# A change to a kernel

A Trainium2 kernel in raw Bass. Each change is traced through the code before it is run; then its result is given, and at the end why.

## The inputs

From the reference program:

~~~python
kernel_name = 'mk_prb_d1_jaxref_r4_92fa31'
~~~

The reference program's inputs, by name, type and shape:

~~~text
L0_attn_x: float32 [2, 1024, 512]
L0_attn_Wq: float32 [512, 512]
L0_attn_Wk: float32 [512, 512]
L0_attn_Wv: float32 [512, 512]
L0_attn_Wo: float32 [512, 512]
L0_ffn_router_weight: float32 [8, 512]
L0_ffn_e_score_correction_bias: float32 [8]
L0_ffn_gate_w: float32 [8, 352, 512]
L0_ffn_up_w: float32 [8, 352, 512]
L0_ffn_down_w: float32 [8, 512, 352]
L0_ffn_shared_gate_w: float32 [704, 512]
L0_ffn_shared_up_w: float32 [704, 512]
L0_ffn_shared_down_w: float32 [512, 704]
~~~

## The kernel

This version passes the check below. Parts that the changes do not touch are left out, as marked.

~~~python
import concourse.bass as bass
from concourse import mybir
from contextlib import ExitStack
F32 = mybir.dt.float32
F32R = mybir.dt.float32r
BF16 = mybir.dt.bfloat16
I32 = mybir.dt.int32
ALU = mybir.AluOpType
ACT = mybir.ActivationFunctionType
AX = mybir.AxisListType
B, S, D = 2, 1024, 512
T = B * S
H, DK = 16, 32
P = 128
NT = T // P
KC = D // P
# ... lines 17 to 23 left out
NORM_SLOTS, YS = 4, 4
# ... lines 25 to 28 left out
SCALE = DK ** -0.5
MASKED = -1e30
def wait(eng, sem, value):
    if not (isinstance(value, int) and value <= 0):
        eng.wait_ge(sem, value)
def pipeline(eng, count, unroll, stages, back=0):
    deepest = max(lag for lag, _ in stages)
    first = max(1, -(-(deepest + back) // unroll))
    last = count // unroll
    def step(i, c):
        for lag, stage in stages:
            turn, at = divmod(c - lag, unroll)
            if isinstance(i, int):
                if 0 <= unroll * (i + turn) + at < count:
                    stage(i + turn, at)
            else:
                stage(i + turn, at)
    for i in range(min(first, last)):
        for c in range(unroll):
            step(i, c)
    if last > first:
        with eng.Fori(first, last) as i:
            for c in range(unroll):
                step(i, c)
    for c in range(count - unroll * last + deepest):
        step(last + c // unroll, c % unroll)
# ... lines 55 to 61 stand in the diff
    xt_dram = nc.dram_tensor("xt_blocks", [NTB, P, 2, KC, TBW], F32, kind="Internal").ap()
    with ExitStack() as ctx:
        ident = ctx.enter_context(nc.sbuf_tensor("ident", [P, P], F32))
        slot_of = ctx.enter_context(nc.sbuf_tensor("slot_of", [P, NT, 2], I32))
# ... lines 66 to 68 left out
        work = ctx.enter_context(nc.sbuf_tensor("work", [P, NT, D], F32))
        r_hi = ctx.enter_context(nc.sbuf_tensor("r_hi", [P, KC, E], F32R))
        r_lo = ctx.enter_context(nc.sbuf_tensor("r_lo", [P, KC, E], F32R))
        def counters(name, n):
            return [ctx.enter_context(nc.semaphore(f"{name}{k}")) for k in range(n)]
        v_stored = counters("v_stored", NORM_SLOTS)
# ... lines 75 to 84 left out
        with ExitStack() as shared_ctx:
            shared_w = [tuple(shared_ctx.enter_context(nc.sbuf_tensor(name + part, shape, F32R))
                              for part in ("_hi", "_lo"))
                        for name, shape in (("sg", [P, KC, F]), ("su", [P, KC, F]),
                                            ("sd", [P, len(FCH), D]))]
            chosen, weight, earlier_of = [
                shared_ctx.enter_context(nc.sbuf_tensor(name, [P, NT, E], F32))
                for name in ("chosen", "weight", "earlier_of")]
            count_of = shared_ctx.enter_context(nc.sbuf_tensor("count_of", [P, 1, E], F32))
            with nc.sbuf_tensor("xt_hi", [P, KC, T], F32R) as xt_hi, \
                    nc.sbuf_tensor("xt_lo", [P, KC, T], F32R) as xt_lo:
                norm_phase(nc, x, wv, xt_hi, xt_lo, ident, v_dram, xn_dram, out, work, v_stored,
                           xn_stored, zeros_stored, router, r_hi, r_lo, passed)
                project_phase(nc, wqk, r_hi, r_lo, bias, xt_hi, xt_lo, ident, chosen, weight,
                              earlier_of, count_of, shared_w, sgate, sup, sdown, qk_hi, qk_lo, work,
                              v_stored + xn_stored, zeros_stored, qk_stored, xt_dram, xt_stored,
                              slot_table, slots_dram)
            attend_phase(nc, x, ident, qk_hi, qk_lo, v_dram, row_dram, xt_dram, shared_w, sgate,
                         sup, sdown, chosen, weight, earlier_of, count_of, slot_of, entry,
                         slot_table, expert_of, slots_dram, out, work, qk_stored, xt_stored)
        with nc.sbuf_tensor("gu_sb", [P, E * KC, 2 * F], F32) as gu_sb, \
                nc.sbuf_tensor("d_sb", [P, E * len(FCH), D], F32) as d_sb, \
                nc.sbuf_tensor("y_tile", [P, YS, D], F32) as y_tile:
            out_phase(nc, wo, gate, up, down, ident, work, gu_sb, d_sb, out, y_tile, y_stored,
                      slot_table, rows, rows_ready, xn_dram, gathered, passed, expert_loaded)
            routed_phase(nc, gate, up, down, ident, gu_sb, d_sb, slot_table, expert_of, xn_dram,
                         work, out, y_stored, rows, rows_ready, gathered, passed, expert_loaded,
                         experts_ready)
def allocator(nc, ctx):
    def sbuf(name, shape, dt=F32):
        return ctx.enter_context(nc.sbuf_tensor(name, shape, dt))
    def psum(name, shape):
        return ctx.enter_context(nc.psum_tensor(name, shape, F32))
    def sem(name):
        return ctx.enter_context(nc.semaphore(name))
# ... lines 120 to 129 left out
def norm_phase(nc, x, wv, xt_hi, xt_lo, ident, v_dram, xn_dram, out, work, v_stored,
               xn_stored, zeros_stored, router, r_hi, r_lo, passed):
    with ExitStack() as ctx:
        sbuf, psum, sem = allocator(nc, ctx)
        U = NORM_SLOTS
        x_tile = sbuf("x_tile", [P, U, D])
        stats = sbuf("stats", [P, U, 6])
        moments = sbuf("moments", [P, U, 2])
# ... lines 138 to 144 stand in the diff
        tile_lo = sbuf("tile_lo", [P, U, KC, P], F32R)
        wv_raw = sbuf("wv_raw", [P, KC, D])
# ... lines 147 to 154 stand in the diff
        hi_saved = sem("hi_saved")
        lo_saved = sem("lo_saved")
        wv_loaded = sem("wv_loaded")
# ... lines 158 to 166 left out
        xn_ready = sem("xn_ready")
        transposed = sem("transposed")
        hi_ready = sem("hi_ready")
# ... lines 170 to 177 stand in the diff
            def _(sp):
                def load(i, c):
                    t = U * i + c
# ... lines 181 to 183 left out
                    sp.dma_start(x_tile[:, c, :], x[bass.ds(t * P, P), :]).then_inc(x_loaded[c], 16)
                def store_xn(i, c):
                    t = U * i + c
                    wait(sp, xn_ready, t + 1)
# ... lines 188 to 203 stand in the diff
                pool.wait_ge(ident_zeroed, 1)
                nc.gpsimd.affine_select(out=ident[:, :], in_=ident[:, :], compare_op=ALU.not_equal,
                                        fill=1.0, base=0, pattern=[[-1, P]],
                                        channel_multiplier=1).then_inc(ident_ready, 1)
            @block.vector
            def _(dve):
# ... lines 210 to 217 left out
                def add_eps(i, c):
# ... lines 219 to 226 left out
                def scale(i, c):
# ... lines 228 to 231 left out
                    nc.vector.tensor_scalar(xn[:, c, :], x_tile[:, c, :], moments[:, c, 0:1],
                                            rstd[:, c:c + 1], ALU.subtract,
                                            ALU.mult).then_inc(xn_ready, 1)
                def lo(i, c):
# ... lines 236 to 239 left out
                    nc.vector.tensor_tensor(tile_lo[:, c], ps_t[c][:, :, :], tile_hi[:, c].bitcast(F32),
                                            ALU.subtract).then_inc(lo_ready, 1)
                def save_lo(i, c):
                    t = U * i + c
# ... lines 244 to 256 stand in the diff
                        dve.wait_ge(wv_hi_ready, 1)
                        nc.vector.tensor_tensor(wv_lo[:, :, :], wv_raw[:, :, :],
                                                wv_hi[:, :, :].bitcast(F32),
# ... lines 260 to 266 stand in the diff
            @block.scalar
            def _(act):
                def split_wv(i, c):
                    if isinstance(i, int) and i == 0 and c == 0:
                        act.wait_ge(wv_loaded, 16)
                        nc.scalar.activation(wv_hi[:, :, :], wv_raw[:, :, :],
                                             ACT.Copy).then_inc(wv_hi_ready, 1)
                def root(i, c):
# ... lines 275 to 278 left out
                def hi(i, c):
# ... lines 280 to 282 left out
                    wait(act, hi_saved, t - U + 1)
                    nc.scalar.activation(tile_hi[:, c], ps_t[c][:, :, :], ACT.Copy).then_inc(hi_ready, 1)
                def save_hi(i, c):
                    t = U * i + c
# ... lines 287 to 300 stand in the diff
            def _(pe):
                pe.wait_ge(ident_ready, 1)
                def transpose(i, c):
                    t = U * i + c
# ... lines 305 to 307 left out
                        last = nc.tensor.transpose(ps_t[c][:, k, :], xn[:, c, k * P:(k + 1) * P],
                                                   ident[:, :])
                    last.then_inc(transposed, 1)
# ... lines 311 to 317 stand in the diff
                            last = nc.tensor.matmul(ps_v[c][:, :], a[:, c, k, :], b[:, k, :],
                                                    start=(n == 0), stop=(n == 3 * KC - 1))
                            n += 1
# ... lines 321 to 325 left out
                pipeline(pe, NT, U, [(0, transpose), (1, first_multiply)])
def project_phase(nc, wqk, r_hi, r_lo, bias, xt_hi, xt_lo, ident, chosen, weight, earlier_of, count_of,
                  shared_w, sgate, sup, sdown, qk_hi, qk_lo, work, norm_stored, zeros_stored,
                  qk_stored, xt_dram, xt_stored, slot_table, slots_dram):
    with ExitStack() as ctx:
        sbuf, psum, sem = allocator(nc, ctx)
        U = 2
        CH = 2 * D // P
# ... lines 334 to 336 left out
        stage_hi, stage_lo = [
            work[:, n * NT // 2:(n + 1) * NT // 2, :].bitcast(F32R).rearrange(
# ... lines 339 to 342 left out
        sd_raw = sbuf("sd_raw", [P, len(FCH), D])
# ... lines 344 to 382 left out
        with nc.Block() as block:
            @block.sync
            def _(sp):
                sp.dma_start(bias_b[:, 0, :], bias.rearrange("(a e) -> a e", a=1).broadcast_to([P, E])).then_inc(bias_loaded, 16)
                def load(i, c):
                    t = U * i + c
                    wait(sp, w_lo_ready, t - U + 1)
                    sp.dma_start(w_raw[:, c], wqk[bass.ds(t, 1)].rearrange("a p k m -> (a p) k m")
                                 ).then_inc(w_loaded[c], 16)
                def store(i, c):
                    t = U * i + c
                    wait(sp, q_lo_ready, NTB * (t + 1))
                    sp.dma_start(qk_hi[bass.ds(t * P, P), :], stage_hi[:, c].bitcast(F32)).then_inc(stored[c], 16)
                    sp.dma_start(qk_lo[bass.ds(t * P, P), :], stage_lo[:, c].bitcast(F32)).then_inc(stored[c], 16)
# ... lines 397 to 417 left out
                pipeline(sp, CH, U, [(0, load), (0, store_xt), (1, load_shared), (0, store_pads), (2, store)],
                         back=CH)
# ... lines 420 to 422 left out
            def _(act):
                def copy_logits(n):
                    act.wait_ge(logits_done, n + 1)
                    nc.scalar.activation(logits_t[:, n * TBW:(n + 1) * TBW], ps_r[0:E, :],
                                         ACT.Copy).then_inc(logits_copied, 1)
                def split(i, c):
# ... lines 429 to 431 left out
                    nc.scalar.activation(w_hi[:, c], w_raw[:, c], ACT.Copy).then_inc(w_hi_ready, 1)
                def evacuate(i, c):
# ... lines 434 to 439 left out
                    for n in range(NTB):
                        wait(act, q_done, NTB * t + n + 1)
                        nc.scalar.activation(stage_hi[:, c, n * TBW:(n + 1) * TBW], ps_q[n][:, :],
                                             ACT.Copy).then_inc(q_hi_ready, 1)
# ... lines 444 to 449 left out
                pipeline(act, CH, U, [(0, split), (1, evacuate)], back=CH)
            @block.tensor
            def _(pe):
# ... lines 453 to 500 left out
                pipeline(pe, CH, U, [(0, multiply), (0, ranks)], back=CH)
            @block.gpsimd
            def _(pool):
# ... lines 504 to 514 left out
                steps = [0]
                def then(instruction):
                    steps[0] += 1
                    instruction.then_inc(routing, 1)
                    pool.wait_ge(routing, steps[0])
                def top2(value, n, flag):
                    then(nc.gpsimd.memset(rank[:, :, 0:n], 0.0))
                    for e in range(n):
                        then(nc.gpsimd.tensor_tensor(
                            lead[:, :, 0:n], value[:, :, e:e + 1].broadcast_to([P, NT, n]),
                            value[:, :, 0:n], ALU.subtract))
# ... lines 526 to 548 left out
                for n, (raw, (hi, lo)) in enumerate(zip((sg_raw, su_raw), shared_w)):
                    nc.gpsimd.tensor_copy(hi[:, :, :], raw[:, :, :]).then_inc(shared_split, 1)
                    pool.wait_ge(shared_split, 2 * n + 1)
                    nc.gpsimd.tensor_tensor(lo[:, :, :], raw[:, :, :], hi[:, :, :].bitcast(F32),
                                            ALU.subtract).then_inc(shared_split, 1)
                hi, lo = shared_w[2]
                for n, part in ((2, (slice(0, P), slice(0, 2))), (3, (slice(0, w), slice(2, 3)))):
                    at = (*part, slice(0, D))
                    nc.gpsimd.tensor_copy(hi[at], sd_raw[at]).then_inc(shared_split, 1)
                    pool.wait_ge(shared_split, 2 * n + 1)
                    nc.gpsimd.tensor_tensor(lo[at], sd_raw[at], hi[at].bitcast(F32),
                                            ALU.subtract).then_inc(shared_split, 1)
            @block.vector
            def _(dve):
                def split(i, c):
                    t = U * i + c
                    wait(dve, w_hi_ready, t + 1)
                    nc.vector.tensor_tensor(w_lo[:, c], w_raw[:, c], w_hi[:, c].bitcast(F32),
                                            ALU.subtract).then_inc(w_lo_ready, 1)
                def evacuate(i, c):
# ... lines 569 to 571 left out
                    for n in range(NTB):
                        cols = slice(n * TBW, (n + 1) * TBW)
                        wait(dve, q_hi_ready, NTB * t + n + 1)
                        nc.vector.tensor_tensor(stage_lo[:, c, cols], ps_q[n][:, :],
                                                stage_hi[:, c, cols].bitcast(F32),
                                                ALU.subtract).then_inc(q_lo_ready, 1)
                steps = [0]
                def then(instruction):
                    steps[0] += 1
                    instruction.then_inc(weighing, 1)
                    dve.wait_ge(weighing, steps[0])
# ... lines 583 to 599 left out
                pipeline(dve, CH, U, [(0, split), (1, evacuate), (0, weigh), (0, take_ranks)],
                         back=CH)
# ... lines 602 to 616 left out
def attend_phase(nc, x, ident, q_hi, q_lo, v_dram, row_dram, xt_dram, shared_w, sgate, sup, sdown,
                 chosen, weight, earlier_of, count_of, slot_of, entry, slot_table, expert_of,
                 slots_dram, out, attended, qk_stored, xt_stored):
    HS = 4
    NB = 12
    HEADS = B * H
    STEPS = HEADS * NB
    QT = S // P
    ROWS = 3 * DK
    VW = 2 * DK + 2
# ... lines 627 to 631 left out
    AHEAD = 2 * NB
    LO_DVE = [4, 8]
    LO_POOL = [n for n in range(NB) if n not in LO_DVE]
    EXP, HI, LO, VALUE = AHEAD, AHEAD + 1, AHEAD + 2, AHEAD + 6
# ... lines 636 to 655 left out
    def step_cost(s):
# ... lines 657 to 660 left out
        if 0 <= s - AHEAD < STEPS:
            n = (s - AHEAD) % NB
# ... lines 663 to 668 left out
    FILL = fill_counts([step_cost(s) for s in range(ALL)], UNITS * PER_UNIT, 12, STEPS + AHEAD, 228.0)
# ... lines 670 to 685 left out
    def head_after(step):
        return max(0, -(-(step - (AHEAD + NB - 1) + 1) // NB) + HS)
# ... lines 688 to 690 left out
                    for k in range(1, NF)]
    DOWN_RAW_AT = [3, 4, 5]
    with ExitStack() as ctx:
# ... lines 694 to 699 stand in the diff
        causal = sbuf("causal", [P, TBW])
        maxima = sbuf("maxima", [P, HS, QT + 4])
        row_stage = sbuf("row_stage", [QT, HS, P], F32R)
# ... lines 703 to 708 left out
        o_part = sbuf("o_part", [P, 4, DK])
        o_sum = sbuf("o_sum", [P, 4, DK])
# ... lines 711 to 714 left out
        d_raw = sbuf("d_raw", [P, NF, D])
# ... lines 716 to 720 left out
        y_acc = sbuf("y_acc", [P, 4, D])
# ... lines 722 to 730 left out
        before = sbuf("before", [P, NT, E])
# ... lines 732 to 735 left out
        ps_o = psum("ps_o", [P, TBW])
        ps_x = psum("ps_x", [P, TBW])
        ps_ot = ps_x[:, 0:4 * VW].rearrange("p (q w) -> p q w", q=4)
# ... lines 739 to 745 stand in the diff
        consts_zeroed = sem("consts_zeroed")
        m_done = sem("m_done")
        m_read = sem("m_read")
# ... lines 749 to 756 left out
        pv_done = sem("pv_done")
# ... lines 758 to 782 left out
        def steps(stages):
            for s in range(ALL):
                for lag, stage in stages:
                    if 0 <= s - lag < STEPS:
                        stage(s - lag)
        with nc.Block() as block:
            @block.sync
            def _(sp):
                def load_head(g):
                    c, h, b = g % HS, g // B, g % B
                    wait(sp, s_done, NB * (g - HS + 1))
                    if g % (B * P // DK) == 0:
                        for chunk in (h * DK // P, (D + h * DK) // P):
# ... lines 796 to 798 left out
                    for n, (q_src, k_src) in enumerate(((q_hi, q_hi), (q_hi, q_lo), (q_lo, q_hi))):
                        at = slice(n * DK, (n + 1) * DK)
                        sp.dma_start(qs[at, c, :].bitcast(F32), q_src[h * DK:(h + 1) * DK, cols]
                                     ).then_inc(head_loaded[c], 16)
                        sp.dma_start(ks[at, c, :].bitcast(F32),
# ... lines 804 to 813 stand in the diff
                    sp.dma_start(xt[:, :, :, :].bitcast(F32), xt_dram[unit % NTB]
                                 ).then_inc(xt_loaded, 16)
                def token_rows(unit, q):
                    t = 4 * (unit % NTB) + q
# ... lines 818 to 838 left out
                for g in range(HEADS + 4):
                    if g < HEADS:
                        load_head(g)
                    if g == HEADS // 2:
# ... lines 843 to 846 left out
                    for unit in range(UNITS):
                        if g == XT_AT[unit]:
                            load_xt(unit)
                        if unit and g == ACC_AT[unit]:
# ... lines 851 to 858 stand in the diff
                        if g == DOWN_RAW_AT[k]:
                            load_shared_down(k)
                store_acc(UNITS - 1)
# ... lines 862 to 864 left out
            def _(pool):
# ... lines 866 to 881 left out
                def place():
# ... lines 883 to 895 left out
                    then(nc.gpsimd.tensor_tensor(
# ... lines 897 to 899 left out
                        ALU.subtract))
# ... lines 901 to 913 left out
                    then(nc.gpsimd.tensor_tensor(started[:, :, :], tile_no[:, :, :]
                                                 .broadcast_to([P, NST, E]),
                                                 first_tile[:, :, :].broadcast_to([P, NST, E]),
                                                 ALU.subtract))
# ... lines 918 to 949 left out
                    for n in (1, 0):
# ... lines 951 to 956 left out
                        if n:
                            placed()
                            then(nc.gpsimd.tensor_tensor(before[:, :, :], chosen[:, :, :],
                                                         before[:, :, :], ALU.subtract))
# ... lines 961 to 967 left out
                    for t in range(NT):
                        for k in range(2):
                            nc.gpsimd.indirect_dma_start(
                                slots_dram, bass.IndirectOffsetOnAxis(slot_of[:, t, k:k + 1], 0),
# ... lines 972 to 989 left out
                def lo(s):
                    n = s % NB
                    if n in LO_POOL:
                        first, w = span(n)
                        wait(pool, hi_ready, s + 1)
                        wait(pool, pv_done, s - NPL + 1)
                        nc.gpsimd.tensor_tensor(prob_lo[:, s % NPL, 0:w], prob[:, s % NP, 0:w],
# ... lines 997 to 1005 stand in the diff
            def _(act):
                def row(s):
                    if s % NB != 0:
                        return
                    g, c = s // NB, s // NB % HS
                    act.wait_ge(row_turned, g + 1)
                    wait(act, row_saved, 16 * (g - HS + 1))
                    nc.scalar.activation(row_stage[:, c, :], ps_row[0:QT, :], ACT.Copy,
                                         scale=-1.0).then_inc(row_ready, 1)
                    act.wait_ge(row_ready, g + 1)
                    act.dma_start(row_dram[g:g + 1, :].rearrange("a (t q) -> (a t) q", t=QT),
                                  row_stage[:, c, :].bitcast(F32)).then_inc(row_saved, 16)
                def load_row(s):
                    if s % NB != 0:
                        return
                    g, c = s // NB, s // NB % HS
# ... lines 1022 to 1031 left out
                def hi(s):
                    first, w = span(s % NB)
                    act.wait_ge(exp_done, s + 1)
                    wait(act, pv_done, s - NPH + 1)
                    nc.scalar.activation(prob_hi[:, s % NPH, 0:w], prob[:, s % NP, 0:w],
                                         ACT.Copy).then_inc(hi_ready, 1)
                def copy_o(s):
# ... lines 1039 to 1041 left out
                    act.wait_ge(pv_done, s + 1)
                    wait(act, o_turned, o - 1)
                    nc.scalar.activation(o_copy[:, o % 2, :], ps_o[0:VW, :],
                                         ACT.Copy).then_inc(o_copied, 1)
# ... lines 1046 to 1052 left out
                def hidden_hi(s):
                    for n in HIDDEN_HI_AT.get(s, ()):
# ... lines 1055 to 1057 left out
                        nc.scalar.activation(hid_hi[0:w, n % NF, :], hid[0:w, :],
                                             ACT.Copy).then_inc(hid_hi_ready, 1)
                def split_shared(s):
                    for k in SPLIT_AT.get(s, ()):
# ... lines 1062 to 1064 left out
                        for n, w_hi in enumerate((sg_hi, su_hi)):
                            nc.scalar.activation(w_hi[:, :, f0:f0 + w], gu_raw[:, n, :, 0:w],
                                                 ACT.Copy).then_inc(gu_hi_ready, 1)
                    for k in DOWN_SPLIT_AT.get(s, ()):
# ... lines 1069 to 1071 left out
                        nc.scalar.activation(sd_hi[0:w, k, :], d_raw[0:w, k, :],
                                             ACT.Copy).then_inc(d_hi_ready, 1)
                for s in range(ALL):
                    for lag, stage in ((COPY, copy_o), (EXP, exp), (ROW + 1, row), (HI, hi),
# ... lines 1076 to 1082 left out
            def _(dve):
                def maximum(s):
                    g, c = s // NB, s // NB % HS
                    t, k0, w = PIECES[s % NB]
                    dve.wait_ge(m_done, s + 1)
                    if s % NB == 0:
                        wait(dve, row_turned, g - HS + 1)
# ... lines 1090 to 1095 left out
                    else:
                        nc.vector.reduce_max(maxima[:, c, QT + t - 4:QT + t - 3],
                                             ps_m[s % NM][:, 0:w], AX.X).then_inc(m_read, 1)
                    if s % NB == NB - 1:
                        dve.wait_ge(m_read, s + 1)
                        nc.vector.tensor_tensor(maxima[:, c, 4:QT], maxima[:, c, 4:QT],
                                                maxima[:, c, QT:QT + 4],
                                                ALU.max).then_inc(max_ready, 1)
                def lo(s):
# ... lines 1105 to 1109 left out
                    wait(dve, pv_done, s - NPL + 1)
                    nc.vector.tensor_tensor(prob_lo[:, s % NPL, 0:w], prob[:, s % NP, 0:w],
                                            prob_hi[:, s % NPH, 0:w].bitcast(F32),
                                            ALU.subtract).then_inc(lo_dve, 1)
                def normalize(s):
# ... lines 1115 to 1120 left out
                    if o == 0:
                        for stored in qk_stored:
                            dve.wait_ge(stored, 32 * (2 * D // P // len(qk_stored)))
                    nc.vector.reciprocal(o_inv[:, :, :], ps_ot[:, :, 2 * DK:2 * DK + 1]).then_inc(normalizing, 1)
                    nc.vector.tensor_copy(o_part[:, :, :], ps_ot[:, :, DK:2 * DK]).then_inc(normalizing, 1)
                def weigh_o(s):
# ... lines 1127 to 1130 left out
                    h, b = g // B, g % B
                    o = 2 * g + half
                    dve.wait_ge(normalizing, 3 * o + 2)
                    nc.vector.tensor_tensor(o_sum[:, :, :], ps_ot[:, :, 0:DK], o_part[:, :, :],
                                            ALU.add).then_inc(normalizing, 1)
                    dve.wait_ge(normalizing, 3 * o + 3)
                    tiles = slice(b * QT + 4 * half, b * QT + 4 * half + 4)
                    nc.vector.tensor_tensor(attended[:, tiles, h * DK:(h + 1) * DK], o_sum[:, :, :],
                                            o_inv[:, :, :].broadcast_to([P, 4, DK]),
# ... lines 1140 to 1157 left out
                def hidden_lo(s):
                    for n in HIDDEN_LO_AT.get(s, ()):
                        w = FCH[n % NF][1]
                        dve.wait_ge(hid_hi_ready, n + 1)
                        nc.vector.tensor_tensor(hid_lo[0:w, n % NF, :], hid[0:w, :],
                                                hid_hi[0:w, n % NF, :].bitcast(F32),
                                                ALU.subtract).then_inc(hid_lo_ready, 1)
# ... lines 1165 to 1171 left out
                def split_shared(s):
                    for k in SPLIT_AT.get(s - 1, ()):
                        f0, w = FCH[k]
                        for n, (w_hi, w_lo) in enumerate(((sg_hi, sg_lo), (su_hi, su_lo))):
                            dve.wait_ge(gu_hi_ready, 2 * k + n + 1)
                            nc.vector.tensor_tensor(w_lo[:, :, f0:f0 + w], gu_raw[:, n, :, 0:w],
                                                    w_hi[:, :, f0:f0 + w].bitcast(F32),
                                                    ALU.subtract).then_inc(gu_lo_ready, 1)
                    for k in DOWN_SPLIT_AT.get(s - 1, ()):
                        f0, w = FCH[k]
                        dve.wait_ge(d_hi_ready, k + 1)
                        nc.vector.tensor_tensor(sd_lo[0:w, k, :], d_raw[0:w, k, :],
                                                sd_hi[0:w, k, :].bitcast(F32),
                                                ALU.subtract).then_inc(d_lo_ready, 1)
                nc.vector.memset(ks[ROWS:ROWS + 1, :, :].bitcast(F32), 1.0).then_inc(consts_ready, 1)
                nc.vector.memset(vs[:, :, :, 2 * DK:].bitcast(F32), 1.0).then_inc(consts_ready, 1)
                for s in range(ALL):
# ... lines 1189 to 1192 left out
                    for lag, stage in ((NORM, normalize), (0, maximum), (LO, lo),
# ... lines 1194 to 1198 left out
            def _(pe):
                turned = {"rows": 0, "outputs": 0}
                def maximum(s):
                    g, c = s // NB, s // NB % HS
                    t, k0, w = PIECES[s % NB]
                    if s % NB == 0:
                        pe.wait_ge(head_loaded[c], 96 * (g // HS + 1))
# ... lines 1206 to 1209 left out
                def turn_row(s):
                    if s % NB != 0:
                        return
                    g, c = s // NB, s // NB % HS
# ... lines 1214 to 1216 left out
                    nc.tensor.transpose(ps_row[0:QT, :], maxima[:, c, 0:QT],
                                        ident[:, :]).then_inc(row_turned, 1)
                    turned["rows"] += 1
                def score(s):
                    g, c = s // NB, s // NB % HS
# ... lines 1222 to 1236 left out
                def value(s):
                    g, c = s // NB, s // NB % HS
                    n = s % NB
# ... lines 1240 to 1246 stand in the diff
                        wait(pe, lo_pool, count(LO_POOL, s))
                    else:
                        wait(pe, lo_dve, count(LO_DVE, s))
                    into = ps_o[0:VW, first:first + w]
                    nc.tensor.matmul(into, vs[:, c, kt, :], prob_hi[:, s % NPH, 0:w],
                                     start=n in STARTS, stop=False)
                    nc.tensor.matmul(into, vs[:, c, kt, :], prob_lo[:, s % NPL, 0:w], start=False,
                                     stop=n in ENDS).then_inc(pv_done, 1)
# ... lines 1255 to 1320 left out
                for s in range(ALL):
                    if 0 <= s - AHEAD < STEPS:
                        score(s - AHEAD)
# ... lines 1324 to 1333 left out
def out_phase(nc, wo, gate, up, down, ident, attended, gu_sb, d_sb, out, y_tile, y_stored,
              slot_table, rows, rows_ready, xn_dram, gathered, passed, expert_loaded):
    with ExitStack() as ctx:
        sbuf, psum, sem = allocator(nc, ctx)
        U = YS
        R = 2
        wo_raw = d_sb[:, E * len(FCH) - KC:, :]
        wo_hi = sbuf("wo_hi", [P, KC, D], F32R)
        wo_lo = sbuf("wo_lo", [P, KC, D], F32R)
        a_tile = sbuf("a_tile", [P, R, D])
# ... lines 1344 to 1346 left out
        ps_y = [psum(f"ps_ay{n}", [P, D]) for n in range(R)]
# ... lines 1348 to 1357 left out
        with nc.Block() as block:
            @block.sync
            def _(sp):
                for k in range(KC):
                    sp.dma_start(wo_raw[:, k, :], wo[:, k, :]).then_inc(wo_loaded[k], 16)
                def load(i, c):
                    t = U * i + c
                    wait(sp, y_stored[c], 16 * i)
                    sp.dma_start(y_tile[:, c, :], out[bass.ds(t * P, P), :]).then_inc(x_loaded[c], 16)
                def store(i, c):
                    t = U * i + c
                    wait(sp, added, t + 1)
                    sp.dma_start(out[bass.ds(t * P, P), :], y_tile[:, c, :]).then_inc(y_stored[c], 16)
# ... lines 1371 to 1375 left out
                pipeline(sp, NT, U, [(0, load), (0, first_experts), (2, store)], back=NT)
            @block.gpsimd
            def _(pool):
                pool.wait_ge(rows_ready, GS)
                for j in range(GS):
                    pool.wait_ge(tile_ready, j + 1)
                    pool.sem_inc(passed, 1)
                    nc.gpsimd.indirect_dma_start(
                        attended[:, j, :], None, xn_dram,
                        bass.IndirectOffsetOnAxis(rows[:, j:j + 1], 0)).then_inc(gathered[j], 16)
            @block.scalar
            def _(act):
                def hi(i, c):
# ... lines 1389 to 1391 left out
                    nc.scalar.activation(a_hi[:, c % R], ps_t[c % R][:, :, :], ACT.Copy).then_inc(hi_ready, 1)
                def split_wo(i, c):
                    if isinstance(i, int) and i == 0 and c == 0:
                        for k in range(KC):
                            act.wait_ge(wo_loaded[k], 16)
                            nc.scalar.activation(wo_hi[:, k, :], wo_raw[:, k, :],
                                                 ACT.Copy).then_inc(wo_hi_ready, 1)
                pipeline(act, NT, U, [(0, hi), (0, split_wo)])
            @block.vector
            def _(dve):
# ... lines 1402 to 1404 left out
                def copy(i, c):
                    t = U * i + c
                    wait(dve, turned, t - R + 1)
                    nc.vector.tensor_copy(a_tile[:, c % R, :], attended[:, bass.ds(t, 1), :]
                                          .rearrange("p a d -> p (a d)")).then_inc(tile_ready, 1)
                def lo(i, c):
                    t = U * i + c
                    wait(dve, hi_ready, t + 1)
                    nc.vector.tensor_tensor(a_lo[:, c % R], ps_t[c % R][:, :, :],
                                            a_hi[:, c % R].bitcast(F32),
                                            ALU.subtract).then_inc(lo_ready, 1)
# ... lines 1416 to 1421 left out
                def split_wo(i, c):
                    if isinstance(i, int) and i == 0 and c == 0:
                        for k in range(KC):
                            dve.wait_ge(wo_hi_ready, k + 1)
                            nc.vector.tensor_tensor(wo_lo[:, k, :], wo_raw[:, k, :],
                                                    wo_hi[:, k, :].bitcast(F32),
                                                    ALU.subtract).then_inc(wo_lo_ready, 1)
                pipeline(dve, NT, U, [(0, copy), (1, lo), (1, split_wo), (2, add)])
            @block.tensor
            def _(pe):
# ... lines 1432 to 1452 left out
                pipeline(pe, NT, U, [(0, turn), (1, multiply)])
def routed_phase(nc, gate, up, down, ident, gu_sb, d_sb, slot_table, expert_of, xn_dram, work, out,
                 y_stored, rows, rows_ready, gathered, passed, expert_loaded, experts_ready):
    with ExitStack() as ctx:
        sbuf, psum, sem = allocator(nc, ctx)
        U = ROW_SLOTS
        R = GS
        NF = len(FCH)
        xg = work[:, 0:R, :]
        y = work[:, R:2 * R, :]
# ... lines 1463 to 1466 left out
        units = work[:, 3 * R:4 * R, :].rearrange("p a d -> p (a d)")
        silu, hid = [units[:, n * HR * F:(n + 1) * HR * F].rearrange("p (u f) -> p u f", u=HR)
                     for n in range(2)]
        hid_t = work[:, 2 * R:2 * R + HR, 0:NF * P].rearrange("p u (k t) -> p u k t", k=NF)
# ... lines 1471 to 1476 left out
        ps_y = [psum(f"ps_ry{n}", [P, D]) for n in range(2)]
# ... lines 1478 to 1490 left out
        def expert(eng, j):
            return eng.value_load(expert_of[0:1, bass.ds(j, 1)], min_val=0, max_val=E - 1)
        def chunk(e, k):
            return gu_sb[:, bass.ds(e * KC + k, 1), :].rearrange("p a f -> p (a f)")
        with nc.Block() as block:
# ... lines 1496 to 1504 left out
            def _(pool):
                def gather(i, c):
# ... lines 1507 to 1512 left out
                    nc.gpsimd.indirect_dma_start(
                        xg[:, c % R, :], None, xn_dram,
                        bass.IndirectOffsetOnAxis(rows[:, c:c + 1], 0)).then_inc(gathered[c % R], 16)
                def scatter(i, c):
# ... lines 1517 to 1523 left out
                    nc.gpsimd.indirect_dma_start(
                        out, bass.IndirectOffsetOnAxis(rows[:, c:c + 1], 0), y[:, c % R, :], None,
                        compute_op=ALU.add).then_inc(scattered, 16)
                pipeline(pool, NST, U, [(0, gather), (3, scatter)])
                pool.wait_ge(scattered, 16 * NST)
            @block.scalar
            def _(act):
                def turn_x(i, c):
# ... lines 1532 to 1534 left out
                    nc.scalar.activation(xg_hi[:, c % X], ps_t[:, :, :], ACT.Copy
                                         ).then_inc(x_hi_ready, 1)
                def weights_hi(i, c, ks):
# ... lines 1538 to 1540 left out
                    for k in ks:
                        wait(act, w_used, KC * j + k - KC + 1)
                        nc.scalar.activation(w_hi[:, k, :], chunk(e, k), ACT.Copy
# ... lines 1544 to 1554 left out
                pipeline(act, NST, U, [(0, turn_x), (0, first_chunks), (1, gate_unit), (0, last_chunk)],
                         back=R)
            @block.vector
            def _(dve):
                def row_numbers(i, c):
# ... lines 1560 to 1563 left out
                    nc.vector.tensor_copy(rows[:, c:c + 1],
                                          slot_table[:, bass.ds(j, 1), 0].bitcast(I32)
# ... lines 1566 to 1579 left out
                def weigh(i, c):
# ... lines 1581 to 1583 left out
                    nc.vector.tensor_scalar(y[:, c % R, :], ps_y[c % 2][:, :],
                                            slot_table[:, bass.ds(j, 1), 1], None,
                                            ALU.mult).then_inc(y_ready, 1)
                def x_lo(i, c):
                    j = U * i + c
                    wait(dve, x_hi_ready, j + 1)
                    nc.vector.tensor_tensor(xg_lo[:, c % X], ps_t[:, :, :], xg_hi[:, c % X].bitcast(F32),
                                            ALU.subtract).then_inc(x_lo_ready, 1)
                def weights_lo(i, c, ks):
                    j = U * i + c
                    e = expert(dve, j)
                    for k in ks:
                        wait(dve, w_hi_ready, KC * j + k + 1)
                        nc.vector.tensor_tensor(w_lo[:, k, :], chunk(e, k),
                                                w_hi[:, k, :].bitcast(F32),
                                                ALU.subtract).then_inc(w_lo_ready, 1)
# ... lines 1600 to 1689 left out
~~~

## The check

Each version is built for the chip and then run in the instruction-level simulator with its race detector on. The run must end, and the outputs must be finite and agree with the reference within bounds. A version can fail by a data race, a semaphore race, a deadlock, NaN or inf, wrong values, a read of memory that it has not written, or a refusal by the build. The simulator fills memory that was never written with NaN and refuses most reads of bytes that still belong to an earlier tile.

## Change 1, to the kernel above

~~~diff
--- before.py
+++ after.py
@@ -55,7 +55,7 @@
 def moe_attention_kernel(nc, x, wqk, wv, wo, router, bias, gate, up, down, sgate, sup, sdown, out):
     qk_hi = nc.dram_tensor("qk_hi", [2 * D, T], F32, kind="Internal").ap()
     qk_lo = nc.dram_tensor("qk_lo", [2 * D, T], F32, kind="Internal").ap()
-    v_dram = nc.dram_tensor("v_rows", [P, NT, H, 2 * DK], F32, kind="Internal").ap()
+    v_dram = nc.dram_tensor("v_rows", [P, NT, H, DK], F32, kind="Internal").ap()
     row_dram = nc.dram_tensor("max_rows", [2 * H, S], F32, kind="Internal").ap()
     xn_dram = nc.dram_tensor("xn_rows", [T + P, D], F32, kind="Internal").ap()
     slots_dram = nc.dram_tensor("slots", [NSLOT, 2], F32, kind="Internal").ap()
@@ -138,7 +138,7 @@
         var_eps = sbuf("var_eps", [P, U])
         std = sbuf("std", [P, U])
         rstd = sbuf("rstd", [P, U])
-        v_rows = U * H * 2 * DK // D
+        v_rows = U * H * DK // D
         xn = work[:, v_rows:v_rows + U, :]
         zeros = work[:, v_rows + U, :]
         tile_hi = sbuf("tile_hi", [P, U, KC, P], F32R)
@@ -147,8 +147,7 @@
         r_raw = sbuf("r_raw", [P, KC, E])
         wv_hi = sbuf("wv_hi", [P, KC, D], F32R)
         wv_lo = sbuf("wv_lo", [P, KC, D], F32R)
-        v_stage = work[:, 0:v_rows, :].bitcast(F32R).rearrange(
-            "p (u a) (h d) -> p u (a h) d", u=U, d=2 * DK)
+        v_stage = work[:, 0:v_rows, :]
         ps_t = [psum(f"ps_t{n}", [P, KC, P]) for n in range(U)]
         ps_v = [psum(f"ps_v{n}", [P, D]) for n in range(U)]
         x_loaded = [sem(f"x_loaded{n}") for n in range(U)]
@@ -170,8 +169,7 @@
         lo_ready = sem("lo_ready")
         v_done = sem("v_done")
         r_loaded = sem("r_loaded")
-        v_hi_ready = sem("v_hi_ready")
-        v_lo_ready = sem("v_lo_ready")
+        v_ready = sem("v_ready")
         zeros_ready = sem("zeros_ready")
         with nc.Block() as block:
             @block.sync
@@ -188,16 +186,17 @@
                     sp.dma_start(xn_dram[bass.ds(t * P, P), :], xn[:, c, :]).then_inc(xn_stored[c], 16)
                 def store_v(i, c):
                     t = U * i + c
-                    wait(sp, v_lo_ready, t + 1)
-                    sp.dma_start(v_dram[:, bass.ds(t, 1)].rearrange("p a h d -> p (a h) d"),
-                                 v_stage[:, c].bitcast(F32)).then_inc(v_stored[c], 16)
+                    wait(sp, v_ready, t + 1)
+                    sp.dma_start(v_dram[:, bass.ds(t, 1)].rearrange("p a h d -> p (a h d)"),
+                                 v_stage[:, c, :]).then_inc(v_stored[c], 16)
                 def store_zeros(i, c):
                     if isinstance(i, int) and i == 1 and c == 0:
                         sp.wait_ge(zeros_ready, 1)
                         sp.dma_start(xn_dram[T:, :], zeros).then_inc(zeros_stored, 16)
                         sp.dma_start(out[T:, :], zeros).then_inc(zeros_stored, 16)
                         sp.dma_start(r_raw[:, :, :], router).then_inc(r_loaded, 16)
-                pipeline(sp, NT, U, [(0, load), (0, store_zeros), (3, store_xn), (5, store_v)])
+                pipeline(sp, NT, U, [(0, load), (0, store_zeros), (3, store_xn), (4, store_v)],
+                         back=NT)
             @block.gpsimd
             def _(pool):
                 nc.gpsimd.memset(ident[:, :], 0.0).then_inc(ident_zeroed, 1)
@@ -244,13 +243,6 @@
                     wait(dve, lo_ready, t + 1)
                     nc.vector.tensor_copy(xt_lo[:, :, bass.ds(t * P, P)], tile_lo[:, c]
                                           ).then_inc(lo_saved, 1)
-                def v_lo(i, c):
-                    t = U * i + c
-                    wait(dve, v_hi_ready, t + 1)
-                    v = v_stage[:, c]
-                    nc.vector.tensor_tensor(v[:, :, DK:], ps_v[c][:, :].rearrange("p (h d) -> p h d", h=H),
-                                            v[:, :, 0:DK].bitcast(F32),
-                                            ALU.subtract).then_inc(v_lo_ready, 1)
                 nc.vector.memset(zeros, 0.0).then_inc(zeros_ready, 1)
                 def split_wv(i, c):
                     if isinstance(i, int) and i == 0 and c == 0:
@@ -260,7 +252,7 @@
                                                 ALU.subtract).then_inc(wv_lo_ready, 1)
                 pipeline(dve, NT, U, [
                     (1, invert), (0, statistics), (1, scale), (2, lo), (0, mean_and_variance),
-                    (2, split_wv), (4, v_lo), (0, add_eps), (2, save_lo)], back=U)
+                    (2, split_wv), (0, add_eps), (2, save_lo)], back=U)
                 dve.wait_ge(wv_hi_ready, 2)
                 nc.vector.tensor_tensor(r_lo[:, :, :], r_raw[:, :, :], r_hi[:, :, :].bitcast(F32),
                                         ALU.subtract).then_inc(wv_lo_ready, 1)
@@ -287,14 +279,12 @@
                     wait(act, hi_ready, t + 1)
                     nc.scalar.activation(xt_hi[:, :, bass.ds(t * P, P)], tile_hi[:, c],
                                          ACT.Copy).then_inc(hi_saved, 1)
-                def v_hi(i, c):
+                def save_v(i, c):
                     t = U * i + c
                     wait(act, v_done, t + 1)
                     wait(act, v_stored[c], 16 * i)
-                    nc.scalar.activation(v_stage[:, c, :, 0:DK],
-                                         ps_v[c][:, :].rearrange("p (h d) -> p h d", h=H),
-                                         ACT.Copy).then_inc(v_hi_ready, 1)
-                pipeline(act, NT, U, [(0, root), (1, hi), (1, split_wv), (1, save_hi), (3, v_hi)])
+                    nc.scalar.activation(v_stage[:, c, :], ps_v[c][:, :], ACT.Copy).then_inc(v_ready, 1)
+                pipeline(act, NT, U, [(0, root), (1, hi), (1, split_wv), (1, save_hi), (3, save_v)])
                 act.wait_ge(r_loaded, 16)
                 nc.scalar.activation(r_hi[:, :, :], r_raw[:, :, :], ACT.Copy).then_inc(wv_hi_ready, 1)
             @block.tensor
@@ -311,7 +301,7 @@
                 def multiply(i, c):
                     t = U * i + c
                     wait(pe, lo_ready, t + 1)
-                    wait(pe, v_lo_ready, t - U + 1)
+                    wait(pe, v_ready, t - U + 1)
                     n = 0
                     for k in range(KC):
                         for a, b in ((tile_hi, wv_hi), (tile_hi, wv_lo), (tile_lo, wv_hi)):
@@ -694,6 +684,7 @@
         sbuf, psum, sem = allocator(nc, ctx)
         qs = sbuf("qs", [P, HS, S], F32R)
         ks = sbuf("ks", [P, HS, S], F32R)
+        v_raw = sbuf("v_raw", [P, QT, DK])
         vs = sbuf("vs", [P, HS, QT, VW], F32R)
         late = sbuf("late", [P, P], F32R)
         eye = sbuf("eye", [P, P], F32R)
@@ -739,7 +730,8 @@
         ps_row = ps_x[:, TBW - P:]
         ps_f = [psum(f"ps_f{n}", [P, TBW]) for n in range(2)]
         head_loaded = [sem(f"head_loaded{n}") for n in range(HS)]
-        values_loaded = [sem(f"values_loaded{n}") for n in range(HS)]
+        values_loaded = sem("values_loaded")
+        values_split = sem("values_split")
         row_saved = sem("row_saved")
         row_loaded = [sem(f"row_loaded{n}") for n in range(2)]
         consts_ready = sem("consts_ready")
@@ -804,10 +796,10 @@
                                      k_src[D + h * DK:D + (h + 1) * DK, cols]
                                      ).then_inc(head_loaded[c], 16)
                 def load_values(g):
-                    c, h, b = g % HS, g // B, g % B
-                    wait(sp, pv_done, NB * (g - HS + 1))
-                    sp.dma_start(vs[:, c, :, 0:2 * DK].bitcast(F32),
-                                 v_dram[:, b * QT:(b + 1) * QT, h, :]).then_inc(values_loaded[c], 16)
+                    h, b = g // B, g % B
+                    wait(sp, values_split, 2 * g)
+                    sp.dma_start(v_raw[:, :, :], v_dram[:, b * QT:(b + 1) * QT, h]
+                                 ).then_inc(values_loaded, 16)
                 def load_xt(unit):
                     wait(sp, up_done, NF * unit)
                     sp.wait_ge(xt_stored, 32 * NTB)
@@ -851,8 +843,8 @@
                             store_acc(unit - 1)
                         if g == ACC_AT[unit]:
                             load_base(unit)
-                    if 0 < g <= HEADS:
-                        load_values(g - 1)
+                    if 2 <= g < HEADS + 2:
+                        load_values(g - 2)
                     for k in range(NF):
                         if g == RAW_AT[k]:
                             load_gate_up(k)
@@ -997,9 +989,21 @@
                                                 prob_hi[:, s % NPH, 0:w].bitcast(F32),
                                                 ALU.subtract).then_inc(lo_pool, 1)
                     next(placing_steps, None)
+                def split_values(s):
+                    g, c = s // NB, s // NB % HS
+                    if s % NB == 0:
+                        pool.wait_ge(values_loaded, 16 * (g + 1))
+                        wait(pool, pv_done, NB * (g - HS + 1))
+                        nc.gpsimd.tensor_copy(vs[:, c, :, 0:DK], v_raw[:, :, :]
+                                              ).then_inc(values_split, 1)
+                    if s % NB == 1:
+                        pool.wait_ge(values_split, 2 * g + 1)
+                        nc.gpsimd.tensor_tensor(vs[:, c, :, DK:2 * DK], v_raw[:, :, :],
+                                                vs[:, c, :, 0:DK].bitcast(F32),
+                                                ALU.subtract).then_inc(values_split, 1)
                 for _ in range(48):
                     next(placing_steps, None)
-                steps([(LO, lo)])
+                steps([(LO, lo), (AHEAD, split_values)])
                 for _ in placing_steps:
                     pass
             @block.scalar
@@ -1240,7 +1244,7 @@
                     qb, kt = BLOCKS[n]
                     first, w = span(n)
                     if n == 0:
-                        pe.wait_ge(values_loaded[c], 16 * (g // HS + 1))
+                        pe.wait_ge(values_split, 2 * (g + 1))
                     if n in STARTS:
                         wait(pe, o_copied, 2 * g + qb)
                     if n in LO_POOL:
~~~

### Trace

1. Hunks in order.
 - `v_dram` shrinks to [128, 16, 16, 32].
 - `v_rows` becomes 4·16·32/512 = 4, moving `xn` and `zeros` within `work`.
 - `v_stage` becomes plain F32 `work[:, 0:4, :]`.
 - `v_hi_ready` and `v_lo_ready` become `v_ready`.
 - `store_v` has lag 4 and the SP pipeline gains `back=NT`.
 - DVE loses `v_lo`; ACT's `v_hi` becomes `save_v`; PE waits on `v_ready`.
 - In attend: new `v_raw` [128, 8, 32]; `values_loaded` is one semaphore; `values_split` is new. SP loads `v_raw` one head later, Pool splits it into `vs`, and PE waits on `values_split`.

2. Do the new places in `work` overlap? `v_stage` takes slots 0..3, `xn` 4..7, `zeros` 8, out of 16. They are disjoint. `save_v` copies `ps_v[c]` [128, 512] F32 to `v_stage[:, c, :]` [128, 512]. The store's DRAM side, "p a h d -> p (a h d)", is 1·16·32 = 512 contiguous elements. Shapes agree, and ACT may read PSUM.

3. `work` is reused in project: `stage_hi` is slots 0..7 and `stage_lo` is 8..15. `xn` has moved from the lo half to the hi half, written by ACT. Does ACT wait for the xn stores before writing? `project_phase` receives `v_stored + xn_stored` as one list `norm_stored`, plus `zeros_stored`. The waits themselves fall in left-out lines (434-439). DVE's `stage_lo` write follows `wait(dve, q_hi_ready, NTB * t + n + 1)`, so it inherits whatever ACT waited for. The joined list suggests both sets are waited at one place; the printed lines neither prove nor contradict it. The store counts are still 4 per slot, so 64.

4. SP pipeline by hand. deepest 4, back 16, unroll 4: first = 5, last = 4, so all four turns are Python integers and no `Fori` is built; the tail runs 4 more steps with i = 4. `store_zeros` fires once, at i = 1, c = 0. Step 4 does load(4), zeros, store_xn(1), store_v(0). Step 19 does store_v(15). Every tile is stored.

5. Does the shorter lag deadlock? At SP step t, `wait(sp, v_ready, t + 1)` for tile t-4 needs `save_v(t-4)`, at ACT step t-1. Before it, ACT issues root(t-1) and hi(t-2), which need x tiles up to t-1, already loaded by SP. `save_v` itself waits `v_stored[c]` at 16·i, the store of t-8, issued at SP step t-4. For t = 4, 8, 19 all prerequisites precede. The wv load lies in a left-out part; it would have to come after the load of step 4 to matter.

6. PE: `wait(pe, v_ready, t - U + 1)` holds multiply(t) until ACT has emptied the same `ps_v[c]` of tile t-4. DVE no longer touches `ps_v`, so the bank is shared by PE and ACT only, ordered by `v_done` one way and `v_ready` the other.

7. Did the removed `v_lo` carry another order? `tile_hi[c]` and `tile_lo[c]` may be rewritten only after multiply(t-4). ACT issues hi(t) at step t+1, after `save_v(t-3)` at step t, which waits `v_done` t-2; that covers t-4. DVE's lo(t) waits `hi_ready` t+1, which follows. So the order is kept without `v_lo`.

8. DVE pipeline: deepest is now 2, back 4, first = 2, last = 4. The loop covers turns 2 and 3; two tail steps finish lag-2 stages for tiles 14 and 15. `split_wv` still meets integer i = 0 at step 2. Nothing is lost.

9. Attend load: `v_dram[:, b * QT:(b + 1) * QT, h]` is [128, 8, 32], matching `v_raw`. Element order (partition, tile, channel) matches `vs[:, c, kt, :]`. Heads: g runs 2..33, so load_values(0)..(31). The loop runs to 35, so all 32 are issued.

10. Is `v_raw` overwritten early? load_values(g) waits `values_split` 2g. Each head adds 2 (copy, subtract), so the last reader of head g-1 has completed. For g = 0 the wait is skipped; g = 15 needs 30; g = 31 needs 62. Only one values DMA is in flight, because load(g) follows split(g-1), which waited for load(g-1). Thus the warning about two DMAs sharing one semaphore does not bite `16 * (g + 1)`.

11. Pool split. The copy runs at Pool step 12g+24, the subtract at 12g+25, the latter after `pool.wait_ge(values_split, 2 * g + 1)`. Operands are SBUF only: F32 in, F32R out, or F32 and a bitcast F32R to F32R. No PSUM is touched. The write into `vs[:, c]` waits `pv_done` 12·(g-3), all value matmuls of head g-4: 12 for g = 4, 336 for g = 31.

12. PE reads `vs` after `values_split` ≥ 2(g+1): 2 for head 0, 64 for head 31. Columns 64 and 65 still come from the DVE memset of `vs[:, :, :, 2 * DK:]`, untouched by the split. All increments of `values_split` come from Pool in an enforced order, so no wait can be met by others.

13. Deadlock round SP, Pool and PE? Value of head g starts at PE step 12g+30; the split needs Pool step 12g+25, whose `lo` is s = 12g-1, needing ACT's hi of step 12g+24. Those precede. SP issues load_values(g) in iteration g+2, after load_head(g+2), which waits `s_done` 12(g-1), scored at step 12g+11: earlier than the split. The extra wait on split(g-1), Pool step 12g+13, comes before head g+3 is needed at step 12g+36. For g = 0, 15 and 31 the margins are alike.

14. Other SP waits now stand before a load Pool needs at step 12g+24. `head_after` gives an iteration G with step ≤ 12G-14, while Pool needs that iteration's values at 12G. If those positions come from it, they close. The block at `g == HEADS // 2` is left out, so its waits are unseen; values(14) behind it are needed at Pool step 192.

15. Space: `v_raw` adds 8·32·4 = 1024 bytes per partition; the total cannot be formed. Semaphores in attend fall from 4 to 2 for values.

16. Weighing: no certain fault is found. The riskiest new access is Pool's write into `vs` from the single `v_raw`, closed by `wait(pool, pv_done, NB * (g - HS + 1))` and `wait(sp, values_split, 2 * g)`. Among the unseen points are ACT's first wait in project, SBUF room, and SP's block at head 16. The forecast is a pass.

Verdict before the run: it passes the check (chance of passing: 82 in 100).

### Result

The version passed the check. It also gave the right result on a Trainium2 chip.

## Why change 1 passed

A near version deadlocked:

~~~text
DeadlockException: Deadlock detected!
simulate(): machine quiescent with 7 timeline(s) still parked — deadlock:
  The program has branches, so an instruction said to be still to come may never run.
  Core 0: ACT is stuck at I-628 (Activation, kernel.py:288): r_loaded (Sem147) is 0 and must be >= 16. Nothing found on this core adds to it.
  Core 0: PL is stuck at I-829 (EventSemaphore, just before kernel.py:493): barrier_Pool_Activation_PE_DVE_SP_gather (Sem96) is 2 and must be >= 4. ACT I-820 (Drain, just before kernel.py:421) would add 1, but comes 2 instructions after I-628, where ACT is stuck; 17 more instructions would add to it.
[cut]
~~~

From that version to this one:

~~~diff
--- before.py
+++ after.py
@@ -196,5 +196,6 @@
                         sp.dma_start(out[T:, :], zeros).then_inc(zeros_stored, 16)
                         sp.dma_start(r_raw[:, :, :], router).then_inc(r_loaded, 16)
-                pipeline(sp, NT, U, [(0, load), (0, store_zeros), (3, store_xn), (4, store_v)])
+                pipeline(sp, NT, U, [(0, load), (0, store_zeros), (3, store_xn), (4, store_v)],
+                         back=NT)
             @block.gpsimd
             def _(pool):
@@ -843,6 +844,6 @@
                         if g == ACC_AT[unit]:
                             load_base(unit)
-                    if 0 < g <= HEADS:
-                        load_values(g - 1)
+                    if 2 <= g < HEADS + 2:
+                        load_values(g - 2)
                     for k in range(NF):
                         if g == RAW_AT[k]:
~~~

The place most easily broken is `store_zeros`, which runs only under `isinstance(i, int) and i == 1 and c == 0`. `pipeline` passes Python integers only for turns below `first = max(1, -(-(deepest + back) // unroll))` and in the tail. The old SP list had deepest lag 5, so `first` was 2 and turn 1 was an integer. Lag 4 for `store_v` alone gives `first` = 1: turns 1 to 3 become a `Fori`, where `i` is not an int, and the tail starts at `i` = 4. `back=NT` gives ceil(20/4) = 5 against `last` = 4, so every full turn is unrolled and `store_zeros` is issued.

The near version has exactly `(4, store_v)])` without `back=NT`. The load of `r_raw`, the one that increments `r_loaded`, is then never emitted. The message agrees: ACT is stuck at an activation, `r_loaded` is 0, must be >= 16, and "Nothing found on this core adds to it". That is `act.wait_ge(r_loaded, 16)`; Pool waits at the barrier behind ACT. The rule comes from the code.

The other difference, `load_values(g - 1)` against `load_values(g - 2)`, lies in a later phase that this run did not reach; its effect is not run. Steps 10 to 13 of the trace close the shipped form from the printed waits.

The trace in hindsight. The forecast was right. Step 4 decided it: it counted first = 5 and last = 4 and found that `store_zeros` fires once, at i = 1, c = 0. It did not say that lag 4 without `back=NT` would have dropped that call, and step 16 named the Pool write into `vs` as the riskiest place instead.



Step 3 rested on left-out waits for the moved `xn`, step 5 on the unseen wv load, step 14 on unseen positions and the block at head 16, and step 15 on an unformed space total. The result settles these for the check: no race, deadlock or build refusal appeared, and the chip run gave the right result.

To carry over. When a stage's lag changes in a pipeline helper that unrolls only its first turns, recompute how many turns keep a Python index, and check that every stage guarded by `isinstance(i, int)` is still emitted and its semaphore still incremented.
